# A change to a kernel

A Trainium2 kernel in Tile. Each change is traced through the code before it is run; then its result is given, and at the end why.

## The inputs

The reference program's inputs, by name, type and shape:

~~~text
x: float32 [8, 256, 512]
ctx_2048: float32 [8, 256, 512]
L0_xattn_Wq: float32 [512, 512]
L0_xattn_Wk: float32 [128, 512]
L0_xattn_Wv: float32 [128, 512]
L0_xattn_Wfc: float32 [512, 512]
L0_xattn_bfc: float32 [512]
L0_ffn_gate_weight: float32 [8, 512]
L0_ffn_gate_w: float32 [8, 352, 512]
L0_ffn_up_w: float32 [8, 352, 512]
L0_ffn_down_w: float32 [8, 512, 352]
L0_ffn_sh_gate_w: float32 [704, 512]
L0_ffn_sh_up_w: float32 [704, 512]
L0_ffn_sh_down_w: float32 [512, 704]
~~~

## The kernel

This version passes the check below.

~~~python
from contextlib import ExitStack
import concourse.bass as bass
import concourse.tile as tile
from concourse import mybir
from concourse.masks import make_identity
from concourse._compat import with_exitstack
F32 = mybir.dt.float32
I32 = mybir.dt.int32
ENG = mybir.EngineType
AF = mybir.ActivationFunctionType
ALU = mybir.AluOpType
AX = mybir.AxisListType
P = 128
B, S, D = 8, 256, 512
NT = B * S
NTT = NT // P
NC = D // P
QC = S // P
H, KVH, HD = 32, 8, 16
GH = H // KVH
NG = KVH // 4
KA = HD + 1
N_EXP, F = 8, 352
FS = 704
N_SH = FS // F
FCH = [(0, 128), (128, 128), (256, 96)]
TB = 512
NTB = NT // TB
TOP_K = 2
S_R = NT + P
N_TILE = TOP_K * NT // P - 1 + N_EXP
W = 528
W_ID = D + N_EXP
EPS = 1e-5
PSUM = bass.MemoryType.PSUM
PAUSE = 0.01, False
@with_exitstack
def xattn_ffn(
    ctx: ExitStack,
    tc: tile.TileContext,
    x: bass.AP,
    ctxT: bass.AP,
    wq: bass.AP,
    wkv: bass.AP,
    wfc: bass.AP,
    bfc: bass.AP,
    wgate: bass.AP,
    wsg: bass.AP,
    wsd: bass.AP,
    wgu: bass.AP,
    wd: bass.AP,
    out: bass.AP,
):
    nc = tc.nc
    ctx.enter_context(tc.manual_schedule(engines={ENG.PE, ENG.Activation, ENG.DVE, ENG.SP}))
    keep = ctx.enter_context(tc.tile_pool(name="keep", bufs=1))
    dram = ctx.enter_context(tc.tile_pool(name="dram", bufs=1, space=bass.MemoryType.DRAM))
    ps_m = ctx.enter_context(tc.tile_pool(name="ps_m", bufs=3, space=PSUM))
    right = ctx.enter_context(ExitStack())
    left = ctx.enter_context(ExitStack())
    ident = keep.tile([P, P], F32, name="ident")
    make_identity(nc, ident)
    t_exp = keep.tile([P, N_TILE], I32, name="t_exp")
    t_row = keep.tile([P, N_TILE], I32, name="t_row")
    t_one = keep.tile([P, N_TILE, N_EXP], F32, name="t_one")
    rows = dram.tile([N_EXP * S_R + P, W], F32, name="rows")
    feed = Shared(right, tc, ps_m, wsg, wsd, out)
    tail = attention(
        left, tc, ps_m, feed, x, ctxT, wq, wkv, wfc, bfc, wgate, out, ident,
        rows, t_exp, t_row, t_one,
    )
    left.close()
    routed(ctx, tc, ps_m, wgu, wd, ident, rows, t_exp, t_row, t_one, out, tail, right)
class Shared:
    TOTAL = (6 * 2 + 2 * 3) * 1.72
    def __init__(self, ph, tc, ps_m, wsg, wsd, out):
        self.nc, self.ps_m, self.wsg, self.wsd, self.out = tc.nc, ps_m, wsg, wsd, out
        wp = ph.enter_context(tc.tile_pool(name="wsh", bufs=1, side="right"))
        self.sums = ph.enter_context(tc.tile_pool(name="sums", bufs=2, side="right"))
        self.act = ph.enter_context(tc.tile_pool(name="act", bufs=1, side="right"))
        self.work = ph.enter_context(tc.tile_pool(name="sg", bufs=2, side="right"))
        self.gu = [
            [wp.tile([P, NC, F], F32, name=f"{n}{e}") for n in ("gate", "up")] for e in range(N_SH)
        ]
        self.down = [wp.tile([P, len(FCH), D], F32, name=f"wsd{e}") for e in range(N_SH)]
        self.hT, self.acc = {}, {}
    def load(self):
        nc = self.nc
        for e in range(N_SH):
            for k in range(2):
                nc.sync.dma_start(self.gu[e][k], self.wsg[e, :, k])
        for e in range(N_SH):
            nc.sync.dma_start(self.down[e], self.wsd[e])
    def pieces(self, b):
        nc, ps_m = self.nc, self.ps_m
        hT = self.hT.pop(b)
        act = self.act.tile([P, N_SH, len(FCH), S], F32, tag="act", name=f"act{b}")
        for e in range(N_SH):
            for fc, (f0, fn) in enumerate(FCH):
                ps = ps_m.tile([P, 2, S], F32, tag="m", name=f"gu{b}_{e}_{fc}")
                for i in range(2):
                    for c in range(NC):
                        nc.tensor.matmul(
                            ps[:fn, i],
                            lhsT=self.gu[e][i][:, c, f0 : f0 + fn],
                            rhs=hT[:, c],
                            start=(c == 0),
                            stop=(c == NC - 1),
                        )
                    if i == 0:
                        yield 1.72, True
                sg = self.work.tile([P, S], F32, tag="sg", name=f"sg{b}_{e}_{fc}")
                nc.scalar.activation(sg[:fn], ps[:fn, 0], AF.Tanh, scale=0.5)
                nc.vector.scalar_tensor_tensor(
                    sg[:fn], sg[:fn], 1.0, ps[:fn, 0], ALU.add, ALU.mult
                )
                nc.vector.scalar_tensor_tensor(
                    act[:fn, e, fc], sg[:fn], 0.5, ps[:fn, 1], ALU.mult, ALU.mult
                )
                yield 1.72, False
        acc = self.acc.pop(b)
        for q in range(QC):
            ps = ps_m.tile([P, D], F32, tag="m", name=f"o{b}_{q}")
            for e in range(N_SH):
                for fc, (_, fn) in enumerate(FCH):
                    nc.tensor.matmul(
                        ps,
                        lhsT=act[:fn, e, fc, q * P : (q + 1) * P],
                        rhs=self.down[e][:fn, fc],
                        start=(e == 0 and fc == 0),
                        stop=(e == N_SH - 1 and fc == len(FCH) - 1),
                    )
                    if (e, fc) in ((0, 1), (1, 0)):
                        yield 1.72, True
            nc.vector.tensor_add(acc[q], ps, acc[q])
            t0 = (b * QC + q) * P
            nc.sync.dma_start(self.out[t0 : t0 + P, :], acc[q])
            yield 1.72, False
class Filler:
    def __init__(self, *stages):
        self.stages = [[g, total, 0.0, ahead] for g, total, ahead in stages]
        self.credit = 0.0
        self.last, self.open = None, False
    def total(self):
        return sum(s[1] for s in self.stages)
    def step(self):
        s = self.last
        if not self.open:
            others = [t for t in self.stages if t is not self.last]
            s = min(others or self.stages, key=lambda t: t[2] / (t[1] * t[3]))
        piece = next(s[0], None)
        if piece is None:
            self.stages.remove(s)
            return
        cost, self.open = piece
        s[2] += cost
        self.credit -= cost
        self.last = s
    def fill(self, amount):
        self.credit += amount
        while self.stages and self.credit > 0:
            self.step()
    def drain(self):
        self.fill(1e9)
class Copies:
    def __init__(self, nc):
        self.by = {"ACT": nc.scalar.copy, "DVE": nc.vector.tensor_copy}
        self.free = "ACT"
    def __call__(self, dst, src):
        self.by[self.free](dst, src)
def routed(ctx, tc, ps_m, wgu, wd, ident, rows, t_exp, t_row, t_one, out, tail, right):
    nc = tc.nc
    weights = ctx.enter_context(tc.tile_pool(name="weights", bufs=1, reuse_waits="tile"))
    early = ctx.enter_context(tc.tile_pool(name="early", bufs=2, reuse_waits="tile"))
    ps_g = ctx.enter_context(tc.tile_pool(name="ps_g", bufs=2, space=PSUM, reuse_waits="tile"))
    ps_y = ctx.enter_context(tc.tile_pool(name="ps_y", bufs=1, space=PSUM, reuse_waits="tile"))
    wgu_all = weights.tile([P, N_EXP, NC, 2 * F], F32, name="wgu_all")
    wd_all = weights.tile([P, N_EXP, len(FCH), D], F32, name="wd_all")
    because = "worked out on the chip, at most N_EXP - 1 and N_EXP * S_R"
    def value(table, i, engine, top):
        return nc.values_load(
            table[0:1, i : i + 1],
            engines=(engine,),
            min_val=0,
            max_val=top,
            skip_runtime_bounds_check_because=because,
        )
    def up_weights(e):
        nc.sync.dma_start(wgu_all[:, e], wgu[e])
    def down_weights(e):
        nc.sync.dma_start(wd_all[:, e], wd[e])
    xs, xTs, acts, aTs, exps, w1s, ids = {}, {}, {}, {}, {}, {}, {}
    def load(i):
        first = value(t_row, i, ENG.SP, N_EXP * S_R)
        xs[i] = early.tile([P, W], F32, tag="xs", bufs=3, name=f"xs{i}")
        nc.sync.dma_start(xs[i], rows[bass.ds(first, P), :])
    def turn(i):
        row = xs.pop(i)
        ps = ps_m.tile([P, NC, P], F32, tag="m", name=f"rx{i}")
        for c in range(NC):
            nc.tensor.transpose(ps[:, c], row[:, c * P : (c + 1) * P], ident)
        xTs[i] = early.tile([P, NC, P], F32, tag="xT", name=f"rxT{i}")
        nc.scalar.copy(xTs[i], ps)
        wt = early.tile([P, N_EXP], F32, tag="wt", name=f"rw{i}")
        nc.vector.tensor_mul(wt, row[:, D : D + N_EXP], t_one[:, i])
        w1s[i] = early.tile([P, 1], F32, tag="w1", bufs=5, name=f"rw1_{i}")
        nc.vector.tensor_reduce(w1s[i], wt, AX.X, ALU.add)
        ids[i] = early.tile([P, 1], I32, tag="id", bufs=6, name=f"rid{i}")
        nc.vector.tensor_copy(ids[i], row[:, W_ID : W_ID + 1].bitcast(I32))
    def up(i):
        e = exps[i] = value(t_exp, i, ENG.PE, min(i, N_EXP - 1))
        seen = wgu_all[:, : min(i + 1, N_EXP)]
        gu = [ps_g.tile([P, F], F32, tag=f"g{k}", name=f"rg{i}_{k}") for k in range(2)]
        xT = xTs.pop(i)
        for k in range(2):
            for c in range(NC):
                w = seen[:, bass.ds(e, 1), c, k * F : (k + 1) * F]
                nc.tensor.matmul(
                    gu[k],
                    lhsT=xT[:, c],
                    rhs=w.rearrange("p o f -> p (o f)"),
                    start=(c == 0),
                    stop=(c == NC - 1),
                )
        sg = work.tile([P, F], F32, tag="sg", name=f"rsg{i}")
        nc.scalar.activation(sg, gu[0], AF.Silu)
        acts[i] = work.tile([P, F], F32, tag="act", name=f"ract{i}")
        nc.vector.tensor_mul(acts[i], gu[1], sg)
    def turn_act(i):
        a = acts.pop(i)
        ps = ps_m.tile([P, len(FCH), P], F32, tag="m", name=f"ra{i}")
        for fc, (f0, fn) in enumerate(FCH):
            nc.tensor.transpose(ps[:fn, fc], a[:, f0 : f0 + fn], ident)
        aT = aTs[i] = work.tile([P, len(FCH), P], F32, tag="aT", name=f"raT{i}")
        nc.vector.tensor_copy(aT[:, :2], ps[:, :2])
        nc.vector.tensor_copy(aT[: FCH[2][1], 2], ps[: FCH[2][1], 2])
    def down(i):
        e = exps.pop(i)
        seen = wd_all[:, : min(i + 1, N_EXP)]
        o = ps_y.tile([P, D], F32, tag="y", name=f"ro{i}")
        aT = aTs.pop(i)
        for fc, (_, fn) in enumerate(FCH):
            w = seen[:fn, bass.ds(e, 1), fc]
            nc.tensor.matmul(
                o,
                lhsT=aT[:fn, fc],
                rhs=w.rearrange("p o d -> p (o d)"),
                start=(fc == 0),
                stop=(fc == len(FCH) - 1),
            )
        y = work.tile([P, D], F32, tag="y", bufs=3, name=f"ry{i}")
        nc.vector.tensor_scalar(y, o, w1s.pop(i), None, ALU.mult)
        nc.gpsimd.indirect_dma_start(
            out=out,
            out_offset=bass.IndirectOffsetOnAxis(ap=ids.pop(i), axis=0),
            in_=y,
            in_offset=None,
            compute_op=ALU.add,
        )
    up_weights(0)
    up_weights(1)
    advance(tail, 3)
    load(0)
    load(1)
    down_weights(0)
    down_weights(1)
    up_weights(2)
    down_weights(2)
    advance(tail, 12)
    turn(0)
    for _ in tail:
        pass
    right.close()
    work = ctx.enter_context(
        tc.tile_pool(name="rwork", bufs=2, side="right", reuse_waits="tile")
    )
    for i in range(N_TILE + 2):
        if i + 2 < N_TILE:
            load(i + 2)
        if i + 3 < N_EXP:
            up_weights(i + 3)
            down_weights(i + 3)
        if i + 1 < N_TILE:
            turn(i + 1)
        if i < N_TILE:
            up(i)
        if 0 <= i - 2:
            down(i - 2)
        if 0 <= i - 1 < N_TILE:
            turn_act(i - 1)
def advance(stage, n):
    for _ in range(n):
        next(stage)
def attention(
    ph, tc, ps_m, feed, x, ctxT, wq, wkv, wfc, bfc, wgate, out, ident,
    rows, t_exp, t_row, t_one,
):
    nc = tc.nc
    cp = ph.enter_context(tc.tile_pool(name="aconst", bufs=1))
    p1 = ph.enter_context(tc.tile_pool(name="p1", bufs=1))
    p2 = ph.enter_context(tc.tile_pool(name="p2", bufs=2))
    p3 = ph.enter_context(tc.tile_pool(name="p3", bufs=3))
    small = ph.enter_context(tc.tile_pool(name="small", bufs=2))
    late = ph.enter_context(tc.tile_pool(name="late", bufs=1))
    ps_s = ph.enter_context(tc.tile_pool(name="ps_s", bufs=1, space=PSUM))
    ps_av = ph.enter_context(tc.tile_pool(name="ps_av", bufs=1, space=PSUM))
    nc.scalar.preload_act_table_set("exp_and_others")
    before = late.tile([P, P], F32, name="before")
    ones = late.tile([P, P], F32, name="ones")
    nc.gpsimd.memset(ones, 1.0)
    nc.gpsimd.affine_select(
        out=before,
        in_=ones,
        compare_op=ALU.is_gt,
        fill=0.0,
        base=0,
        pattern=[[1, P]],
        channel_multiplier=-1,
    )
    numbers = late.tile([P, N_EXP + NTT], I32, name="numbers")
    nc.gpsimd.iota(numbers[:, :N_EXP], pattern=[[S_R, N_EXP]], base=0, channel_multiplier=0)
    nc.gpsimd.iota(numbers[:, N_EXP:], pattern=[[P, NTT]], base=0, channel_multiplier=1)
    number_f = late.tile([P, 1], F32, name="number_f")
    nc.vector.tensor_copy(number_f, numbers[:, N_EXP : N_EXP + 1])
    first = late.tile([P, N_EXP], F32, name="first")
    nc.vector.tensor_copy(first, numbers[:, :N_EXP])
    count = late.tile([P, N_EXP], F32, name="count")
    nc.gpsimd.memset(count, 0.0)
    empty = late.tile([P, W], F32, name="empty")
    nc.gpsimd.memset(empty, 0.0)
    nc.gpsimd.iota(
        empty[:, W_ID : W_ID + 1].bitcast(I32), pattern=[[0, 1]], base=NT, channel_multiplier=1
    )
    mhalf = late.tile([P, QC], F32, name="mhalf")
    nc.gpsimd.memset(mhalf, -0.5)
    lower = late.tile([P, N_EXP, N_EXP], F32, name="lower")
    nc.gpsimd.memset(lower, 1.0)
    nc.gpsimd.affine_select(
        out=lower,
        in_=lower,
        compare_op=ALU.is_gt,
        fill=0.0,
        base=0,
        pattern=[[1, N_EXP], [-1, N_EXP]],
        channel_multiplier=0,
    )
    nm = [cp.tile([P, NG, GH, P], F32, name=f"nm{qc}") for qc in range(QC)]
    for t in nm:
        nc.gpsimd.memset(t, 0.0)
    vs = [cp.tile([P, QC, KVH, 32], F32, name=f"v{i}") for i in range(3)]
    for t in vs:
        nc.gpsimd.memset(t, 1.0)
    qtok = [cp.tile([P, NG * GH, 4, 32], F32, name=f"qtok{qc}") for qc in range(QC)]
    for t in qtok:
        nc.gpsimd.memset(t, 0.0)
    ktok = cp.tile([P, QC, KVH, 32], F32, name="ktok")
    nc.gpsimd.memset(ktok, 1.0)
    def load_tiles(pool, b, key):
        tiles = []
        for q in range(QC):
            t = pool.tile([P, D], F32, tag=f"{key}{q}", bufs=2, name=f"{key}{b}_{q}")
            nc.sync.dma_start(t, x[(b * QC + q) * P : (b * QC + q + 1) * P, :])
            tiles.append(t)
        return tiles
    def load_batch(b):
        xt = load_tiles(p2, b, "x")
        cT = p2.tile([P, NC, S], F32, tag="cT", name=f"cT{b}")
        nc.sync.dma_start(cT, ctxT[b])
        return xt, cT
    loaded = {0: load_batch(0)}
    wkv_sb = cp.tile([P, NC, 2 * KVH * HD], F32, name="wkv_sb")
    nc.sync.dma_start(wkv_sb, wkv)
    wq_sb = cp.tile([P, NC, D], F32, name="wq_sb")
    nc.sync.dma_start(wq_sb, wq)
    loaded[1] = load_batch(1)
    bfc_sb = cp.tile([P, D], F32, name="bfc_sb")
    nc.sync.dma_start(bfc_sb, bfc.partition_broadcast(P))
    wg_sb = cp.tile([P, NC, N_EXP], F32, name="wg_sb")
    nc.sync.dma_start(wg_sb, wgate)
    wfc_sb = cp.tile([P, NC, D], F32, name="wfc_sb")
    nc.sync.dma_start(wfc_sb, wfc)
    nc.sync.dma_start(out[NT:, :], empty[:, :D])
    nc.sync.dma_start(rows[N_EXP * S_R :, :], empty)
    def layernorm(tiles, b, key, width):
        mv = small.tile([P, QC, 2], F32, tag=f"mv{key}", name=f"mv{key}{b}")
        for q in range(QC):
            st = small.tile([P, 6], F32, tag="st", name=f"st{key}{b}_{q}")
            nc.vector.bn_stats(st, tiles[q])
            nc.vector.bn_aggr(mv[:, q], st)
        rstd = small.tile([P, QC], F32, tag=f"rstd{key}", name=f"rstd{key}{b}")
        nc.vector.tensor_scalar(rstd, mv[:, :, 1], EPS, None, ALU.add)
        nc.gpsimd.tensor_tensor(rstd, rstd, mhalf, ALU.pow)
        normed = []
        for q in range(QC):
            n = small.tile([P, width], F32, tag=f"row{key}", name=f"ln{key}{b}_{q}")
            nc.vector.tensor_scalar(
                n[:, :D], tiles[q], mv[:, q, 0:1], rstd[:, q : q + 1], ALU.subtract, ALU.mult
            )
            normed.append(n)
        return normed
    def transposed(row, dst, name):
        ps = ps_m.tile([P, NC, P], F32, tag="m", name=name)
        for c in range(NC):
            nc.tensor.transpose(ps[:, c], row[:, c * P : (c + 1) * P], ident)
        copy(dst, ps)
    copy = Copies(nc)
    qTs, kTs, os_ = {}, {}, {}
    def project(b):
        xt, cT = loaded.pop(b)
        normed = layernorm(xt, b, "a", D)
        v = vs[b % 3]
        ps = ps_m.tile([P, QC, 2, KVH, HD], F32, tag="m", name=f"pkv{b}")
        for kc in range(QC):
            for c in range(NC):
                nc.tensor.matmul(
                    ps[:, kc].rearrange("p o g d -> p (o g d)"),
                    lhsT=cT[:, c, kc * P : (kc + 1) * P],
                    rhs=wkv_sb[:, c],
                    start=(c == 0),
                    stop=(c == NC - 1),
                )
            if kc == 0:
                yield 1.72, True
        copy(ktok[:, :, :, 1:KA], ps[:, :, 0])
        copy(v[:, :, :, :HD], ps[:, :, 1])
        yield 1.72, False
        xT = p1.tile([P, NC, S], F32, tag="xT", name=f"xT{b}")
        for q in range(QC):
            transposed(normed[q], xT[:, :, q * P : (q + 1) * P], f"tx{b}_{q}")
            yield 0.44, False
        kT = p3.tile([P, NG, S], F32, tag="kT", name=f"kT{b}")
        kTs[b] = kT
        ps = ps_m.tile([P, NG, S], F32, tag="m", name=f"tk{b}")
        for G in range(NG):
            for kc in range(QC):
                nc.tensor.transpose(
                    ps[:, G, kc * P : (kc + 1) * P],
                    ktok[:, kc, 4 * G : 4 * G + 4].rearrange("p r d -> p (r d)"),
                    ident,
                )
        copy(kT, ps)
        yield 0.44, False
        for qc in range(QC):
            ps = ps_m.tile([P, NG * GH * 4, HD], F32, tag="m", name=f"pq{b}_{qc}")
            for c in range(NC):
                nc.tensor.matmul(
                    ps.rearrange("p h d -> p (h d)"),
                    lhsT=xT[:, c, qc * P : (qc + 1) * P],
                    rhs=wq_sb[:, c],
                    start=(c == 0),
                    stop=(c == NC - 1),
                )
                if c == 1:
                    yield 1.72, True
            to = qtok[qc].rearrange("p g r d -> p (g r) d")
            copy(to[:, :, 1:KA], ps)
            yield 1.72, False
        qT = p3.tile([P, NG, GH, S], F32, tag="qT", name=f"qT{b}")
        qTs[b] = qT
        for qc in range(QC):
            for G in range(NG):
                ps = ps_m.tile([P, GH, P], F32, tag="m", name=f"tq{b}_{qc}_{G}")
                for j in range(GH):
                    nc.tensor.transpose(
                        ps[:, j], qtok[qc][:, G * GH + j].rearrange("p r d -> p (r d)"), ident
                    )
                copy(qT[:, G, :, qc * P : (qc + 1) * P], ps)
                yield 0.44, False
    def maxima(b):
        qT, kT = qTs[b], kTs[b]
        def place(G, j0):
            ps = ps_m.tile([P, 2, S], F32, tag="m", name=f"tn{b}_{G}_{j0}")
            for j in range(2):
                for qc in range(QC):
                    nc.tensor.transpose(
                        ps[:, j, qc * P : (qc + 1) * P], nm[qc][:, G, j0 + j], ident
                    )
            nc.vector.tensor_add(qT[:, G, j0 : j0 + 2], ps, qT[:, G, j0 : j0 + 2])
        ready = []
        for G in range(NG):
            for j0 in range(0, GH, 2):
                for qc in range(QC):
                    ps = ps_s.tile([P, 4, 2, S], F32, tag="s", name=f"s1_{b}_{G}_{qc}_{j0}")
                    for j in range(2):
                        for r in range(4):
                            band = slice(32 * r, 32 * r + KA)
                            nc.tensor.matmul(
                                ps[:, r, j],
                                lhsT=qT[band, G, j0 + j, qc * P : (qc + 1) * P],
                                rhs=kT[band, G],
                                start=True,
                                stop=True,
                            )
                    to = nm[qc][:, G, j0 : j0 + 2].rearrange("p j (r x) -> p r j x", x=32)
                    nc.vector.tensor_reduce(to[:, :, :, 0], ps, AX.X, ALU.max, negate=True)
                    yield
                    if ready:
                        place(*ready.pop())
                    yield
                ready.append((G, j0))
        place(*ready.pop())
    def softmax(b):
        qT, kT, v = qTs.pop(b), kTs.pop(b), vs[b % 3]
        o = [p2.tile([P, D], F32, tag=f"o{qc}", bufs=1, name=f"o{b}_{qc}") for qc in range(QC)]
        os_[b] = o
        avs_ = {}
        def values(G, j0, kc, ex):
            if kc == 0:
                avs_[G, j0] = ps_av.tile([P, 2, S], F32, tag="av", name=f"av{b}_{G}_{j0}")
            av = avs_[G, j0]
            for r in range(4):
                nc.tensor.matmul(
                    av[32 * r : 32 * r + 32],
                    lhsT=v[:, kc, 4 * G + r],
                    rhs=ex[:, r],
                    start=(kc == 0),
                    stop=(kc == QC - 1),
                )
            if kc == QC - 1:
                sb = p2.tile([P, 2, S], F32, tag="avs", name=f"avs{b}_{G}_{j0}")
                nc.vector.tensor_copy(sb, av)
                return G, j0, sb
        def divide(G, j0, sb):
            ps = ps_m.tile([P, QC, 2, 4, 32], F32, tag="m", name=f"to{b}_{G}_{j0}")
            for qc in range(QC):
                for j in range(2):
                    nc.tensor.transpose(
                        ps[:, qc, j].rearrange("p r d -> p (r d)"),
                        sb[:, j, qc * P : (qc + 1) * P],
                        ident,
                    )
            rec = small.tile([P, QC, 2, 4, 1], F32, tag="rec", name=f"rec{b}_{G}_{j0}")
            nc.vector.reciprocal(rec, ps[:, :, :, :, HD : HD + 1])
            half = D // NG
            for qc in range(QC):
                to = o[qc][:, G * half : (G + 1) * half].rearrange(
                    "p (r j d) -> p j r d", r=4, j=GH
                )
                nc.vector.tensor_mul(
                    to[:, j0 : j0 + 2],
                    ps[:, qc, :, :, :HD],
                    rec[:, qc].to_broadcast([P, 2, 4, HD]),
                )
        behind, done = [], []
        for G in range(NG):
            for j0 in range(0, GH, 2):
                for kc in range(QC):
                    ps = ps_s.tile([P, 4, 2, S], F32, tag="s", name=f"s2_{b}_{G}_{kc}_{j0}")
                    for r in range(4):
                        band = slice(32 * r, 32 * r + KA)
                        nc.tensor.matmul(
                            ps[:, r],
                            lhsT=kT[band, G, kc * P : (kc + 1) * P],
                            rhs=qT[band, G, j0 : j0 + 2],
                            start=True,
                            stop=True,
                        )
                    ex = p2.tile([P, 4, 2, S], F32, tag="ex", name=f"ex{b}_{G}_{kc}_{j0}")
                    nc.scalar.activation(ex, ps, AF.Exp, scale=HD**-0.5)
                    yield
                    if done:
                        divide(*done.pop())
                    if behind:
                        done.append(values(*behind.pop()))
                        if done[-1] is None:
                            done.pop()
                    behind.append((G, j0, kc, ex))
                    yield
        last = values(*behind.pop())
        yield
        divide(*last)
    def close(b):
        acc = feed.acc[b] = load_tiles(feed.sums, b, "acc")
        for q in range(QC):
            nc.gpsimd.tensor_add(acc[q], acc[q], bfc_sb)
        o = os_.pop(b)
        for qc in range(QC):
            oT = p2.tile([P, NC, P], F32, tag="oT", bufs=1, name=f"oT{b}_{qc}")
            transposed(o[qc], oT, f"too{b}_{qc}")
            yield 0.44, False
            ps = ps_m.tile([P, D], F32, tag="m", name=f"fc{b}_{qc}")
            for c in range(NC):
                nc.tensor.matmul(
                    ps, lhsT=oT[:, c], rhs=wfc_sb[:, c], start=(c == 0), stop=(c == NC - 1)
                )
                if c == 1:
                    yield 1.72, True
            nc.vector.tensor_add(acc[qc], ps, acc[qc])
            yield 1.72, False
        n_rows = layernorm(acc, b, "f", W)
        hT = feed.hT[b] = feed.sums.tile([P, NC, S], F32, tag="hT", name=f"hT{b}")
        for qc, n in enumerate(n_rows):
            yield PAUSE
            yield PAUSE
            transposed(n, hT[:, :, qc * P : (qc + 1) * P], f"th{b}_{qc}")
        yield 0.9, False
        yield PAUSE
        yield from router(b, hT, n_rows)
    def ranks(s, n, name):
        shape = [P, QC, n, n]
        mine, other = s.unsqueeze(3).to_broadcast(shape), s.unsqueeze(2).to_broadcast(shape)
        gt = small.tile(shape, F32, tag=f"gt{n}", bufs=2, name=f"gt{name}")
        nc.vector.tensor_tensor(gt, other, mine, ALU.is_gt)
        eq = small.tile(shape, F32, tag=f"eq{n}", bufs=2, name=f"eq{name}")
        nc.vector.tensor_tensor(eq, other, mine, ALU.is_equal)
        nc.vector.tensor_mul(eq, eq, lower[:, :n, :n].unsqueeze(1).to_broadcast(shape))
        nc.vector.tensor_add(gt, gt, eq)
        rank = small.tile([P, QC, n], F32, tag=f"rank{n}", bufs=2, name=f"rank{name}")
        nc.vector.tensor_reduce(rank, gt, AX.X, ALU.add)
        return rank
    def router(b, hT, n_rows):
        ps = ps_m.tile([P, QC, N_EXP], F32, tag="m", name=f"lg{b}")
        for qc in range(QC):
            for c in range(NC):
                nc.tensor.matmul(
                    ps[:, qc],
                    lhsT=hT[:, c, qc * P : (qc + 1) * P],
                    rhs=wg_sb[:, c],
                    start=(c == 0),
                    stop=(c == NC - 1),
                )
        shape = [P, QC, N_EXP]
        top = small.tile([P, QC, 1], F32, tag="top", name=f"top{b}")
        nc.vector.tensor_reduce(top, ps, AX.X, ALU.max)
        s = small.tile(shape, F32, tag="score", name=f"score{b}")
        nc.vector.tensor_tensor(s, ps, top.to_broadcast(shape), ALU.subtract)
        nc.scalar.activation(s, s, AF.Exp)
        total = small.tile([P, QC, 1], F32, tag="total", name=f"total{b}")
        nc.vector.tensor_reduce(total, s, AX.X, ALU.add)
        nc.vector.reciprocal(total, total)
        nc.vector.tensor_mul(s, s, total.to_broadcast(shape))
        pairs = s.rearrange("p q (g e) -> p q g e", e=2)
        best = small.tile([P, QC, 4], F32, tag="best", name=f"best{b}")
        nc.vector.tensor_reduce(best, pairs, AX.X, ALU.max)
        gr = ranks(best, 4, f"g{b}")
        gm = small.tile([P, QC, 4], F32, tag="gm", name=f"gm{b}")
        nc.vector.tensor_scalar(gm, gr, 2.0, None, ALU.is_lt)
        nc.vector.tensor_mul(pairs, pairs, gm.unsqueeze(3).to_broadcast([P, QC, 4, 2]))
        er = ranks(s, N_EXP, f"e{b}")
        sel = small.tile(shape, F32, tag="sel", name=f"sel{b}")
        nc.vector.tensor_scalar(sel, er, float(TOP_K), None, ALU.is_lt)
        nc.vector.tensor_mul(s, s, sel)
        yield 1.0, False
        for _ in range(3):
            yield PAUSE
        pos = ps_m.tile([P, 2, QC, N_EXP], F32, tag="m", name=f"pos{b}")
        flat = sel.rearrange("p q e -> p (q e)")
        for k, m in enumerate((before, ones)):
            nc.tensor.matmul(
                pos[:, k].rearrange("p q e -> p (q e)"), lhsT=m, rhs=flat, start=True, stop=True
            )
        place = small.tile(shape, F32, tag="place", name=f"place{b}")
        for qc in range(QC):
            nc.vector.tensor_add(place[:, qc], count, first)
            nc.vector.tensor_add(place[:, qc], place[:, qc], pos[:, 0, qc])
            nc.vector.tensor_add(count, count, pos[:, 1, qc])
        for qc in range(QC):
            tt = b * QC + qc
            nc.vector.tensor_copy(n_rows[qc][:, D : D + N_EXP], s[:, qc])
            nc.gpsimd.tensor_copy(
                n_rows[qc][:, W_ID : W_ID + 1].bitcast(I32),
                numbers[:, N_EXP + tt : N_EXP + tt + 1],
            )
            nc.gpsimd.memset(n_rows[qc][:, W_ID + 1 :], 0.0)
        for k in range(TOP_K):
            mine = small.tile(shape, F32, tag="mine", name=f"mine{b}_{k}")
            nc.vector.scalar_tensor_tensor(mine, er, float(k), place, ALU.is_equal, ALU.mult)
            at = small.tile([P, QC, 1], F32, tag="at", name=f"at{b}_{k}")
            nc.vector.tensor_reduce(at, mine, AX.X, ALU.add)
            idx = small.tile([P, QC, 1], I32, tag="idx", bufs=4, name=f"idx{b}_{k}")
            nc.vector.tensor_copy(idx, at)
            for qc in range(QC):
                send(n_rows[qc], idx[:, qc])
    def send(row, idx):
        dma = nc.gpsimd.indirect_dma_start(
            out=rows,
            out_offset=bass.IndirectOffsetOnAxis(ap=idx, axis=0),
            in_=row,
            in_offset=None,
        ).ins
        tc.declare_no_dep(dma, group="rows", reason="no two of them write the same row")
        tc.add_to_no_dep_group("rows", dma)
    def plan():
        n16 = late.tile([P, NTT], F32, name="n16")
        nc.vector.tensor_copy(n16, numbers[:, N_EXP:])
        nc.vector.tensor_scalar(n16, n16, n16[:, 0:1], None, ALU.subtract)
        behind = late.tile([P, N_EXP], F32, name="behind")
        nc.vector.tensor_add(behind, count, first)
        nc.vector.tensor_scalar(behind, behind, number_f[:, 0:1], None, ALU.add)
        b_idx = late.tile([P, N_EXP, 1], I32, name="b_idx")
        nc.vector.tensor_copy(b_idx[:, :, 0], behind)
        for e in range(N_EXP):
            send(empty, b_idx[:, e])
        shape = [P, N_EXP, NTT]
        more = late.tile(shape, F32, name="more")
        nc.vector.tensor_tensor(
            more,
            count.unsqueeze(2).to_broadcast(shape),
            n16.unsqueeze(1).to_broadcast(shape),
            ALU.is_gt,
        )
        tiles = late.tile([P, N_EXP], F32, name="tiles")
        nc.vector.tensor_reduce(tiles, more, AX.X, ALU.add)
        nc.vector.tensor_scalar(tiles, tiles, 1.0, None, ALU.max)
        shape = [P, N_EXP, N_EXP]
        upto = late.tile(shape, F32, name="upto")
        nc.vector.tensor_mul(upto, lower, tiles.unsqueeze(1).to_broadcast(shape))
        start = late.tile([P, N_EXP], F32, name="start")
        nc.vector.tensor_reduce(start, upto, AX.X, ALU.add)
        end = late.tile([P, N_EXP], F32, name="end")
        nc.vector.tensor_add(end, start, tiles)
        nt_i = late.tile([P, N_TILE], I32, name="nt_i")
        nc.gpsimd.iota(nt_i, pattern=[[1, N_TILE]], base=0, channel_multiplier=0)
        n_t = late.tile([P, N_TILE], F32, name="n_t")
        nc.vector.tensor_copy(n_t, nt_i)
        shape = [P, N_TILE, N_EXP]
        mine = n_t.unsqueeze(2).to_broadcast(shape)
        here = late.tile(shape, F32, name="here")
        nc.vector.tensor_tensor(here, mine, end.unsqueeze(1).to_broadcast(shape), ALU.is_ge)
        e_t = late.tile([P, N_TILE], F32, name="e_t")
        nc.vector.tensor_reduce(e_t, here, AX.X, ALU.add)
        nc.vector.tensor_tensor(t_one, mine, start.unsqueeze(1).to_broadcast(shape), ALU.is_ge)
        nc.vector.tensor_sub(t_one, t_one, here)
        base = late.tile([P, N_EXP], F32, name="base")
        nc.vector.scalar_tensor_tensor(base, start, float(-P), first, ALU.mult, ALU.add)
        nc.vector.tensor_mul(here, t_one, base.unsqueeze(1).to_broadcast(shape))
        row = late.tile([P, N_TILE], F32, name="row")
        nc.vector.tensor_reduce(row, here, AX.X, ALU.add)
        nc.vector.scalar_tensor_tensor(row, n_t, float(P), row, ALU.mult, ALU.add)
        no = late.tile([P, N_TILE], F32, name="no")
        nc.vector.tensor_scalar(no, e_t, N_EXP - 0.5, None, ALU.is_gt)
        rest = late.tile([P, N_TILE], F32, name="rest")
        nc.vector.tensor_scalar(rest, row, -1.0, float(N_EXP * S_R), ALU.mult, ALU.add)
        nc.vector.tensor_mul(rest, rest, no)
        nc.vector.tensor_add(row, row, rest)
        nc.vector.tensor_copy(t_row, row)
        nc.vector.tensor_sub(e_t, e_t, no)
        nc.vector.tensor_copy(t_exp, e_t)
    PROJECT = 6 * 1.72 + 7 * 0.44
    CLOSE = 2 * (0.44 + 2 * 1.72) + 0.9 + 1.0 + 8 * PAUSE[0]
    for _ in project(0):
        pass
    loaded[2] = load_batch(2)
    other = Filler((project(1), PROJECT, 1.0))
    share = other.total() / 8
    for k, _ in enumerate(maxima(0)):
        if k % 2 == 0:
            other.fill(share)
    other.drain()
    feed.load()
    ends = None
    for b in range(B):
        if b + 3 < B:
            loaded[b + 3] = load_batch(b + 3)
        stages = []
        if b >= 2:
            stages.append((feed.pieces(b - 2), feed.TOTAL, 1.0))
        if b + 2 < B:
            stages.append((project(b + 2), PROJECT, 1.2))
        if b >= 1:
            stages.append((close(b - 1), CLOSE, 1.2))
        other = Filler(*stages)
        share = other.total() / 8
        scores, weights = maxima(b + 1) if b + 1 < B else None, softmax(b)
        for k in range(8):
            if scores:
                next(scores)
            if ends:
                next(ends, None)
                ends = None
            copy.free = "ACT"
            if scores:
                other.fill(0.6 * share)
            next(weights)
            next(weights)
            if scores:
                next(scores)
            copy.free = "DVE"
            other.fill(0.4 * share if scores else share)
        other.drain()
        if scores:
            next(scores, None)
        next(weights)
        ends = weights
    next(ends, None)
    copy.free = "ACT"
    last, rest = close(B - 1), feed.pieces(B - 2)
    more = False
    for _ in last:
        more = True
        while more:
            _, more = next(rest, (0, False))
    plan()
    for _ in rest:
        pass
    return feed.pieces(B - 1)
def kernel(**inputs):
    import numpy as np
    import concourse.bacc as bacc
    from concourse.bass_utils import run_bass_kernel_spmd
    a = {k: np.asarray(v) for k, v in inputs.items()}
    def chunked(w):
        return w.T.reshape(NC, P, -1).transpose(1, 0, 2)
    def up(w):
        return w.reshape(-1, F, D).transpose(0, 2, 1).reshape(-1, NC, P, F).transpose(0, 2, 1, 3)
    def down(w):
        t = np.zeros((w.shape[0], len(FCH) * P, D), w.dtype)
        t[:, :F] = w
        return t.reshape(-1, len(FCH), P, D).transpose(0, 2, 1, 3)
    arrays = {
        "x": a["x"].reshape(NT, D),
        "ctxT": a["ctx_2048"].transpose(0, 2, 1).reshape(B, NC, P, S).transpose(0, 2, 1, 3),
        "wq": chunked(a["L0_xattn_Wq"])
        .reshape(P, NC, NG, 4, GH, HD)
        .transpose(0, 1, 2, 4, 3, 5)
        .reshape(P, NC, D),
        "wkv": np.concatenate([chunked(a["L0_xattn_Wk"]), chunked(a["L0_xattn_Wv"])], axis=2),
        "wfc": chunked(a["L0_xattn_Wfc"]),
        "bfc": a["L0_xattn_bfc"],
        "wgate": chunked(a["L0_ffn_gate_weight"]),
        "wsg": np.stack([up(a["L0_ffn_sh_gate_w"]), up(a["L0_ffn_sh_up_w"])], axis=2),
        "wsd": down(a["L0_ffn_sh_down_w"].T.reshape(N_SH, F, D)),
        "wgu": np.concatenate([up(a["L0_ffn_gate_w"]), up(a["L0_ffn_up_w"])], axis=3),
        "wd": down(a["L0_ffn_down_w"].transpose(0, 2, 1)),
    }
    arrays = {k: np.ascontiguousarray(v) for k, v in arrays.items()}
    nc = bacc.Bacc("TRN2", target_bir_lowering=False, num_devices=1)
    args = [nc.dram_tensor(k, v.shape, F32, kind="ExternalInput").ap() for k, v in arrays.items()]
    args.append(nc.dram_tensor("y", (NT + P, D), F32, kind="ExternalOutput").ap())
    with tile.TileContext(nc) as tc:
        xattn_ffn(tc, *args)
    r = run_bass_kernel_spmd(nc, [arrays], core_ids=[0])
    return r.results[0]["y"][:NT].reshape(B, S, D)
~~~

## The check

Each version is built for the chip and then run in the instruction-level simulator with its race detector on. The run must end, and the outputs must be finite and agree with the reference within bounds. A version can fail by a data race, a semaphore race, a deadlock, NaN or inf, wrong values, a read of memory that it has not written, or a refusal by the build. The simulator fills memory that was never written with NaN and refuses most reads of bytes that still belong to an earlier tile. Tile gives a tile its slot at its first write; tiles of one tag take their slots in the order in which the code first writes them, while other ready work may be reordered; a deadlock over slots is found when the kernel is built.

## Change 1, to the kernel above

~~~diff
--- before.py
+++ after.py
@@ -381,7 +381,7 @@
     nc.sync.dma_start(wfc_sb, wfc)
     nc.sync.dma_start(out[NT:, :], empty[:, :D])
     nc.sync.dma_start(rows[N_EXP * S_R :, :], empty)
-    def layernorm(tiles, b, key, width):
+    def layernorm(tiles, b, key, width, bufs):
         mv = small.tile([P, QC, 2], F32, tag=f"mv{key}", name=f"mv{key}{b}")
         for q in range(QC):
             st = small.tile([P, 6], F32, tag="st", name=f"st{key}{b}_{q}")
@@ -392,7 +392,7 @@
         nc.gpsimd.tensor_tensor(rstd, rstd, mhalf, ALU.pow)
         normed = []
         for q in range(QC):
-            n = small.tile([P, width], F32, tag=f"row{key}", name=f"ln{key}{b}_{q}")
+            n = small.tile([P, width], F32, tag=f"row{key}", bufs=bufs, name=f"ln{key}{b}_{q}")
             nc.vector.tensor_scalar(
                 n[:, :D], tiles[q], mv[:, q, 0:1], rstd[:, q : q + 1], ALU.subtract, ALU.mult
             )
@@ -404,10 +404,10 @@
             nc.tensor.transpose(ps[:, c], row[:, c * P : (c + 1) * P], ident)
         copy(dst, ps)
     copy = Copies(nc)
-    qTs, kTs, os_ = {}, {}, {}
+    qTs, kTs, os_, to_route = {}, {}, {}, {}
     def project(b):
         xt, cT = loaded.pop(b)
-        normed = layernorm(xt, b, "a", D)
+        normed = layernorm(xt, b, "a", D, 2)
         v = vs[b % 3]
         ps = ps_m.tile([P, QC, 2, KVH, HD], F32, tag="m", name=f"pkv{b}")
         for kc in range(QC):
@@ -587,15 +587,14 @@
                     yield 1.72, True
             nc.vector.tensor_add(acc[qc], ps, acc[qc])
             yield 1.72, False
-        n_rows = layernorm(acc, b, "f", W)
+        n_rows = layernorm(acc, b, "f", W, 4)
         hT = feed.hT[b] = feed.sums.tile([P, NC, S], F32, tag="hT", name=f"hT{b}")
         for qc, n in enumerate(n_rows):
             yield PAUSE
             yield PAUSE
             transposed(n, hT[:, :, qc * P : (qc + 1) * P], f"th{b}_{qc}")
+        to_route[b] = hT, n_rows
         yield 0.9, False
-        yield PAUSE
-        yield from router(b, hT, n_rows)
     def ranks(s, n, name):
         shape = [P, QC, n, n]
         mine, other = s.unsqueeze(3).to_broadcast(shape), s.unsqueeze(2).to_broadcast(shape)
@@ -608,7 +607,8 @@
         rank = small.tile([P, QC, n], F32, tag=f"rank{n}", bufs=2, name=f"rank{name}")
         nc.vector.tensor_reduce(rank, gt, AX.X, ALU.add)
         return rank
-    def router(b, hT, n_rows):
+    def router(b):
+        hT, n_rows = to_route.pop(b)
         ps = ps_m.tile([P, QC, N_EXP], F32, tag="m", name=f"lg{b}")
         for qc in range(QC):
             for c in range(NC):
@@ -640,7 +640,7 @@
         sel = small.tile(shape, F32, tag="sel", name=f"sel{b}")
         nc.vector.tensor_scalar(sel, er, float(TOP_K), None, ALU.is_lt)
         nc.vector.tensor_mul(s, s, sel)
-        yield 1.0, False
+        yield 0.9, False
         for _ in range(3):
             yield PAUSE
         pos = ps_m.tile([P, 2, QC, N_EXP], F32, tag="m", name=f"pos{b}")
@@ -671,6 +671,7 @@
             nc.vector.tensor_copy(idx, at)
             for qc in range(QC):
                 send(n_rows[qc], idx[:, qc])
+        yield 0.9, False
     def send(row, idx):
         dma = nc.gpsimd.indirect_dma_start(
             out=rows,
@@ -737,7 +738,8 @@
         nc.vector.tensor_sub(e_t, e_t, no)
         nc.vector.tensor_copy(t_exp, e_t)
     PROJECT = 6 * 1.72 + 7 * 0.44
-    CLOSE = 2 * (0.44 + 2 * 1.72) + 0.9 + 1.0 + 8 * PAUSE[0]
+    CLOSE = 2 * (0.44 + 2 * 1.72) + 0.9 + 4 * PAUSE[0]
+    ROUTER = 2 * 0.9 + 3 * PAUSE[0]
     for _ in project(0):
         pass
     loaded[2] = load_batch(2)
@@ -755,6 +757,7 @@
         stages = []
         if b >= 2:
             stages.append((feed.pieces(b - 2), feed.TOTAL, 1.0))
+            stages.append((router(b - 2), ROUTER, 2.0))
         if b + 2 < B:
             stages.append((project(b + 2), PROJECT, 1.2))
         if b >= 1:
@@ -784,15 +787,16 @@
         ends = weights
     next(ends, None)
     copy.free = "ACT"
-    last, rest = close(B - 1), feed.pieces(B - 2)
-    more = False
-    for _ in last:
-        more = True
-        while more:
-            _, more = next(rest, (0, False))
+    before_last = router(B - 2)
+    other = Filler((before_last, ROUTER, 3.0), (feed.pieces(B - 2), feed.TOTAL, 1.0))
+    for _ in close(B - 1):
+        other.fill(1.72)
+    for _ in before_last:
+        pass
+    for _ in router(B - 1):
+        other.fill(1.72)
     plan()
-    for _ in rest:
-        pass
+    other.drain()
     return feed.pieces(B - 1)
 def kernel(**inputs):
     import numpy as np
~~~

### Trace

**1. The diff, hunk by hunk.**
- `layernorm` gains `bufs`, passed to the tile of tag `row{key}` in pool `small`.
- New dict `to_route`; `project` passes `bufs=2` for `rowa`, the pool's own value.
- `close` passes 4 for `rowf` ([128, 528] fp32, 2112 B), stores `to_route[b] = hT, n_rows`, and no longer runs `router`.
- `router(b)` pops `hT, n_rows` from `to_route`; one cost changes; a last `yield 0.9, False` follows the sends.
- `CLOSE`, `ROUTER`: pacing weights only.
- Main loop: `router(b - 2)` is a stage for b ≥ 2.
- Tail: `router(6)` and `feed.pieces(6)` interleave with `close(7)`; then `router(7)`, `plan()`, drain. This touches tag `m` of `ps_m` (3 banks), `count`, `hT`, `rows`.

**2. Is `to_route[b]` filled before the pop?** `close(b)` runs in trip b+1 and `other.drain()` exhausts it. `router(b)` is a generator, so its pop runs at its first `next`, in trip b+2.
- Trip 2 pops 0 (stored in trip 1), trip 5 pops 3, trip 7 pops 5.
- The tail pops 6 (stored in trip 7), then 7 after `for _ in close(B - 1)` ends.

All eight routers run once, in order 0 to 7.

**3. Slots of `rowf`.** Each batch takes 2 tiles, written in trip b+1 by `tensor_scalar(n[:, :D], ...)` and last read by `send(n_rows[qc], ...)` in trip b+2.
- Trip 1: batch 0 holds 2 slots.
- Trip 3: batch 2 needs batch 0's slots, whose sends were all traced before trip 2's drain ended.
- Tail: batch 7 joins batch 6; batch 5 finished in trip 7.

Could a send wait on something behind the new write? It needs only `idx` and the row columns, written earlier on DVE and, from column 520 on, on GpSimd. No cycle forms.

**4. Slots of `hT`** (pool `sums`, 2 slots). `hT{b}` now has a late reader, the `lg{b}` matmuls, in trip b+2. `feed.pieces(b)` reads it in that same trip, so its lifetime ends in the same trip as before. `hT{b+2}` is first written in trip b+3, after the drain. In the tail `hT6` and `hT7` fill both slots, `hT5` being finished. `self.hT.pop(b)` removes only a dict entry; `to_route` holds its own reference.

**5. Row contents at the send.** Columns 0:512 come from `layernorm`, 512:520 from `tensor_copy(..., s[:, qc])`, 520 from the GpSimd copy of `numbers`, 521:528 from the memset. The last three stay inside `router`, above the sends. All 528 columns are written.

**6. `count` and the router's small tags.** `score`, `sel` and `rank8` live across yields. Can two routers overlap? Each trip holds one router and drains it. In the tail `for _ in before_last: pass` ends router 6 before `router(B - 1)` starts. `plan()` follows the exhausted loop over router 7, so its `tensor_add(behind, count, first)` comes after the last `tensor_add(count, count, pos[:, 1, qc])`, a dependency Tile tracks. The destination rows are the same numbers as before, so the claim that no two sends share a row still holds.

**7. The tail by hand, tag `m`.** Each yield adds 1.72 of credit; the figure is the credit left.
1. After `too7_0`: `lg6` piece, `gu6_0_0` opened, −0.90.
2. `fc7_0` open: `gu6_0_0` closed. Two live.
3. `fc7_0` closed: pause, `gu6_0_1` opened, −0.91.
4. `too7_1`: `gu6_0_1` closed.
5. `fc7_1` open: pause, `gu6_0_2` opened, −0.92. Two live.
6. `fc7_1` closed: `gu6_0_2` closed.
7. Pause: router's third pause, `gu6_1_0` opened, −0.93.
8. Pause: `gu6_1_0` closed.
9. After `th7_0`: `pos6` and the sends, −0.11.
10. `gu6_1_1` opened.
11. After `th7_1`: `gu6_1_1` closed.

Router 7 then yields five times: the spent `before_last` returns `None` and is removed, `gu6_1_2` opens and closes, `o6_0` opens, continues, `pos7` runs beside it, `o6_0` closes. `plan()` uses no PSUM; the drain runs `o6_1`. At most two tiles are open in trace order against three slots.

Does the interleave break an accumulation? The Trainium skill, "PSUM — Partial Sum Buffer", states that a first matmul clears written-bits only in its own bank. Each live `m` tile has its own bank, so `pos7` leaves `o6_0` intact.

**8. Main loop, tag `m`.** `lg{b}` is read by `top` and `s` before the first yield, and `pos{b}` is consumed within its piece; every router yield carries `False`. `step` returns to an open piece first, so the Filler holds at most one open tile. Between two fills come at most `divide` and `place`: three tiles, three slots.

**9. SBUF, since `rowf` grows by 2 × 2112 = 4224 B.** Bytes per partition during attention, each tile rounded up to 32 B:
- `keep` 2080
- right side: `wsh` 34816, `sums` 16384, `act` 6144, `sg` 2048 = 59392
- `aconst` 47232, `p1` 4096, `p2` 43008, `p3` 30720
- `small`: `rowa` 4096, `rowf` 8448, `gt8`/`eq8` 2048, `gt4`/`eq4` 512, the rest 1600 = 16704
- `late` 6848

The total is 210080. The Trainium skill, "SBUF — State Buffer", gives about 208 KiB usable, which leaves about 2,750 B.

Is the rounding right? The untouched routed phase holds, before `right.close()`, `weights` 139264, `early` 10848, right side 59392 and `keep` 2080 = 211584 B, and it builds. With 128 B rounding that phase would total 213248 B, over the about 212,800 B usable, so the finer rounding is the one that agrees with the passing build. The new attention total lies 1504 B under a total known to fit.

**10. Engines and removed waits.** No instruction, operand or engine is new. The removed `while more` loop held no waits; it only kept `rest` closed between steps of `close`, the case counted in step 7. The `Exp` and `Tanh` calls change neighbours, and both belong to the preloaded `exp_and_others`.

**11. Weighing.** No fault is certain on any schedule. The narrowest margin is SBUF space, 210080 B against about 212,800 B; a miss there would be a refusal by the build. The riskiest new access is the late `send(n_rows[qc], ...)` beside the next batch's `layernorm`, closed by `layernorm(acc, b, "f", W, 4)` together with the drain in each trip. The version is expected to build, finish and match the reference.

Verdict before the run: it passes the check (chance of passing: 88 in 100).

### Result

The version deadlocked.

~~~text
DeadlockException: Deadlock detected!
Tile o2_1_1250 (needed by I-1435, InstTensorTensor from kernel.py::539) is waiting for a slot of tag 'o1' of pool 'p2' (bufs=1); all of that tag's slots are held by o1_1_824.
Tile too1_1_1500 (needed by I-1501, InstMatmult from kernel.py::404) is waiting for a slot of tag 'm' of pool 'ps_m' (bufs=3); all of that tag's slots are held by gu0_1_0_1415, pos0_1449, to2_0_0_1427.
If the tiles on a line above must be live at the same time, raise bufs= for their tag or give some of them another tag.
  line 834, in kernel: with tile.TileContext(nc) as tc:
~~~

## Trying a fix

`o2_1`, first written by `divide` in `softmax(2)` at k = 3, needs the only slot of `o1`, held by `o1_1` until `close(1)` transposes it into `too1_1`. That transpose lacks an `m` slot: `gu0_1_0`, `to2_0_0` and `pos0` await DVE reads no earlier than the stalled multiply. Before `divide` the Filler gets 3.6 shares, 24.70 of 54.89. The new router stage and the smaller `CLOSE` make close's third pick, `too1_1`, miss that; the credit ends with `gu0_1_0` open. `pos0` follows, then `too1_1`. Trip 7, with three shares, 15.56, has the same slip. The repair must trace `too` of quarter 1 before `divide` in every trip. A second `o` slot per tag costs 4096 B against the trace's spare of about 2,750 B, so close's weight is raised instead.

~~~diff
--- before.py
+++ after.py
@@ -762,5 +762,5 @@
             stages.append((project(b + 2), PROJECT, 1.2))
         if b >= 1:
-            stages.append((close(b - 1), CLOSE, 1.2))
+            stages.append((close(b - 1), CLOSE, 2.0))
         other = Filler(*stages)
         share = other.total() / 8
~~~

With weight 2.0, `too` of quarter 1 starts after 18.98 of 24.70 in trips 2 to 5, 15.10 of 18.67 in trip 6 and 15.10 of 15.56 in trip 7; trip 1 needs 8.20 of 9.94. The `o` slots are then released by earlier traced work. Trip 7 is narrow but deterministic. No space is added; `rowf`, `hT` and `acc` still reuse slots finished a trip earlier. A later fault hidden by the deadlock remains possible. Chance of passing: 88 in 100.

The patched version passed the check.

The run confirms that raising close's weight removes the deadlock; the patched version was not run on a chip. It cures the fault and keeps the split router, but `close` is traced earlier and loses part of its spread. Safety still hangs on the weights, with 0.46 of credit in trip 7. "The repair must trace" is too strong: a second slot for tag `o1` alone, the tag that the message names, would also let this write proceed. By step 9's count its 2048 B fit in the spare of about 2,750 B, but that was not run.

## Why change 1 failed

A write to a tag's only slot waits for every read of the old tile, even one traced later. The Trainium skill, "PSUM — Partial Sum Buffer", states that the VectorE queue is strict FIFO, and `tc.manual_schedule` names `ENG.DVE`, so its traced order is kept: reads traced behind the blocked write cannot free their banks. Before the change, `close` at 3.88/11.688 = 0.3320 came just below `pieces` at 0.3333, so its third pick fell in k=2, ahead of `divide`.

On a chip. The build stops while the instructions are being ordered, so no program exists and nothing reaches a chip.

The trace in hindsight. Step 1 dismissed the cause: "`CLOSE`, `ROUTER`: pacing weights only." Those weights set the emission order, and no step visited `o`, whose single slot per tag depends on that order. Steps 3 and 4 checked only names that the diff shows.

Step 8's count holds as an upper bound in trace order, but its conclusion that three slots suffice is false: "Between two fills come at most `divide` and `place`: three tiles, three slots." It assumed a slot is free once its last reader is traced. A slot is free only once that reader runs, and here all three last readers sat at or behind a blocked DVE write.

Step 7 ran the `Filler` by hand for the tail only; the same count for trip 2 would have shown the order. Step 11's "No fault is certain on any schedule" therefore fails. The patched version changes that order alone, and it passed, so the space total of step 9, which step 11 called the narrowest margin, was not the obstacle.

To carry over. When a change adds a stage or alters the weights that interleave generators under a manual schedule, replay the new order for a steady trip and for the first and last ones, and check every tag shared between stages whose slots can all be held at once, single-slot tags first, including tags the diff never names. Where no slot is spare, the last read of the old tile must be emitted before the first write of the new one, or be able to run without anything that is held up behind that write.
